# A change to a kernel

A Trainium2 kernel in raw Bass. Each change is traced through the code before it is run; then its result is given, and at the end why.

## The inputs

From the reference program:

~~~python
kernel_name = 'mk_gnn_ffn_d4_gnn_r32_24a8f5'
~~~

The reference program's inputs, by name, type and shape:

~~~text
x: float32 [3125, 256]
src: int32 [50000]
dst: int32 [50000]
edge_attr_64: float32 [50000, 64]
L0_gnn_W_fc: float32 [256, 256]
L0_gnn_W_e: float32 [64, 256]
L0_gnn_attn_h: float32 [8, 32]
L0_gnn_attn_e: float32 [8, 32]
L0_gnn_attn_t: float32 [8, 32]
L0_gnn_bias: float32 [8, 32]
L0_ffn_Wr: float32 [256, 8]
L0_ffn_br: float32 [8]
L0_ffn_W1: float32 [8, 256, 256]
L0_ffn_b1: float32 [8, 256]
L0_ffn_g1: float32 [8, 256]
L0_ffn_be1: float32 [8, 256]
L0_ffn_m1: float32 [8, 256]
L0_ffn_v1: float32 [8, 256]
L0_ffn_W2: float32 [8, 256, 256]
L0_ffn_b2: float32 [8, 256]
L0_ffn_g2: float32 [8, 256]
L0_ffn_be2: float32 [8, 256]
L0_ffn_m2: float32 [8, 256]
L0_ffn_v2: float32 [8, 256]
L0_ffn_Wo: float32 [8, 256, 256]
L0_ffn_bo: float32 [8, 256]
L1_gnn_Wq: float32 [256, 256]
L1_gnn_bq: float32 [256]
L1_gnn_Wk: float32 [256, 256]
L1_gnn_bk: float32 [256]
L1_gnn_Wv: float32 [256, 256]
L1_gnn_bv: float32 [256]
L1_gnn_Ws: float32 [256, 256]
L1_gnn_bs: float32 [256]
L1_gnn_Wl: float32 [3, 256, 256]
L1_gnn_bl: float32 [3, 256]
L1_gnn_Wr: float32 [3, 256, 256]
L1_gnn_gamma: float32 [3, 256]
L1_gnn_beta: float32 [3, 256]
L1_gnn_alpha_res: float32 []
L1_ffn_Wg: float32 [256, 8]
L1_ffn_bg: float32 [8]
L1_ffn_bias: float32 [8]
L1_ffn_W1: float32 [8, 256, 512]
L1_ffn_b1: float32 [8, 512]
L1_ffn_W2: float32 [8, 512, 256]
L1_ffn_b2: float32 [8, 256]
L2_gnn_W: float32 [256, 256]
L2_gnn_att_src: float32 [4, 64]
L2_gnn_att_dst: float32 [4, 64]
L2_gnn_bias: float32 [256]
L2_ffn_router_w: float32 [8, 256]
L2_ffn_w1: float32 [8, 256, 256]
L2_ffn_b1: float32 [8, 256]
L2_ffn_w2: float32 [8, 256, 256]
L2_ffn_b2: float32 [8, 256]
L3_gnn_W_in: float32 [256, 256]
L3_gnn_b_in: float32 [256]
L3_gnn_W_u0: float32 [320, 256]
L3_gnn_b_u0: float32 [256]
L3_gnn_W_u1: float32 [320, 256]
L3_gnn_b_u1: float32 [256]
L3_gnn_W_ro: float32 [256, 256]
L3_gnn_b_ro: float32 [256]
L3_ffn_W_fx: float32 [256, 512]
L3_ffn_b_fx: float32 [512]
L3_ffn_W_x: float32 [256, 512]
L3_ffn_b_x: float32 [512]
L3_ffn_W_slice: float32 [64, 64]
L3_ffn_b_slice: float32 [64]
L3_ffn_W_q: float32 [64, 64]
L3_ffn_W_k: float32 [64, 64]
L3_ffn_W_v: float32 [64, 64]
L3_ffn_W_out: float32 [512, 256]
L3_ffn_b_out: float32 [256]
L3_ffn_temperature: float32 [1, 8, 1, 1]
~~~

## The kernel

This version passes the check below. Parts that the changes do not touch are left out, as marked.

~~~python
from contextlib import ExitStack
import numpy as np
import concourse.bass as bass
from concourse import mybir
ALU = mybir.AluOpType
ACT = mybir.ActivationFunctionType
F32 = mybir.dt.float32
BF16 = mybir.dt.bfloat16
I32 = mybir.dt.int32
U32 = mybir.dt.uint32
AX_X = mybir.AxisListType.X
ds = bass.ds
P = 128
N = 3125
NT = -(-N // P)
NP_ = NT * P
E = 50000
D = 256
KD = D // P
EA = 64
STEPS = 416
GROUPS = 4
SPG = STEPS // GROUPS
SLOTS = STEPS * P
ROWS = -(-E // P) + 1
# ... lines 26 to 28 left out
NE = 8
CH = 5
TOK = CH * P
assert STEPS >= ROWS - 1 + NT - 1 and NT % CH == 0
# ... lines 33 to 40 stand in the diff
        self.eng, self.sem, self.at = eng, sem, start
    def then(self, ins):
        ins.then_inc(self.sem, 1)
        self.at = self.at + 1
        return ins
    def wait(self):
        self.eng.wait_ge(self.sem, self.at)
    def link(self, ins):
        self.then(ins)
        self.wait()
# ... lines 51 to 55 left out
    def sem(self, name):
        s = self.nc.alloc_semaphore(name + "_" + str(self.nc.next_id()))
        self.sems.append(s)
        return s
    def sb(self, name, shape, dt):
        return self.ctx.enter_context(self.nc.sbuf_tensor(name + "_" + str(self.nc.next_id()), shape, dt))
    def ps(self, name, shape, dt=F32):
        return self.ctx.enter_context(self.nc.psum_tensor(name + "_" + str(self.nc.next_id()), shape, dt))
# ... lines 64 to 70 left out
def edge_steps(nc, g):
    with Phase(nc) as ph:
        sb, ps, sem = ph.sb, ph.ps, ph.sem
# ... lines 74 to 77 left out
        ones = sb("ones", [P, P], F32)
# ... lines 79 to 82 left out
        rows = sb("rows", [P, 2, NT], F32)
        span = sb("span", [P, NT], F32)
        nst = sb("nst", [P, NT], F32)
        cum = sb("cum", [P, NT], F32)
        first = sb("first", [P, NT], F32)
        base = sb("base", [P, NT + 1], F32)
# ... lines 89 to 97 left out
        zero_rows = sb("zero_rows", [P, D], F32)
        cnt_ps = ps("cnt_ps", [P, NT + 1])
        loaded, consts, counted, summed, done, own, stored, gown = (
            sem(x) for x in ("loaded", "consts", "counted", "summed", "done", "own", "stored", "gown"))
        with nc.Block() as block:
            @block.sync
            def _(sp):
                sp.dma_start(dst_i[:], g.ins["dst_grid"]).then_inc(loaded, 16)
                sp.wait_ge(done, 1)
                with nc.allow_non_contiguous_dma("step tables of 4-byte elements"):
                    sp.dma_start(g.row_dram.rearrange("(g p) -> p g", g=GROUPS), g.row_b[:]).then_inc(stored, 16)
                    sp.dma_start(g.tile_dram.rearrange("(g p) -> p g", g=GROUPS), tile_i[:]).then_inc(stored, 16)
                sp.wait_ge(stored, 32)
                sp.dma_start(g.row_row[:], g.row_dram.rearrange("(a n) -> a n", a=1)).then_inc(stored, 16)
# ... lines 112 to 118 stand in the diff
                o.then(nc.gpsimd.memset(ones[:], 1.0))
                o.then(nc.gpsimd.memset(g.ident[:], 0.0))
                o.then(nc.gpsimd.memset(g.identb[:], 0.0))
# ... lines 122 to 131 left out
            def _(dve):
                o = Order(dve, own)
                v = nc.vector
                dve.wait_ge(loaded, 16)
# ... lines 136 to 166 left out
            def _(pe):
                pe.wait_ge(counted, 1)
                nc.tensor.matmul(cnt_ps[:], ones[0:ER, :], cnt[:], start=True, stop=True).then_inc(summed, 1)
def slot_tables(nc, g):
    with Phase(nc) as ph:
        sb, ps, sem = ph.sb, ph.ps, ph.sem
# ... lines 173 to 184 left out
        turned = ps("turned", [P, 2, 512])
        loaded, own, tabbed, turn, taken, sent, sames, fr, loc_out = (sem(x) for x in (
            "loaded", "own", "tabbed", "turn", "taken", "sent", "sames", "fr", "loc_out"))
# ... lines 188 to 190 left out
            def _(pool):
                for q in range(GROUPS):
                    nc.gpsimd.indirect_dma_start(
                        out=ids_i[:, q, :, :].rearrange("p c l -> p (c l)"), out_offset=None, in_=g.ins["ids"],
                        in_offset=bass.IndirectOffsetOnAxis(ap=g.row_b[:, q:q + 1], axis=0)).then_inc(loaded, 16)
# ... lines 196 to 261 left out
def by_partition(ap):
    return ap.rearrange("(k p) c -> p k c", p=P)
# ... lines 264 to 270 left out
def node_rows(nc, g, srcs, w_drams, cols, bias, sinks, ln=False, xn=None, xt=None, relu_add=None):
    S = len(srcs)
# ... lines 273 to 277 left out
        sb, ps, sem = ph.sb, ph.ps, ph.sem
        w = sb("w", [P, S, KD, max(cols, 8)], F32)
        brow = sb("brow", [P, max(cols, 8)], F32)
        rows = sb("rows", [P, 2 * CH, D], F32) if ln and xn is None else None
# ... lines 282 to 287 left out
        ps_t = ps("ps_t", [P, 4, 512])
        ps_o = ps("ps_o", [P, 4, 512])
        w_in, own, rows_set, var_set, std_set, turned, taken, multiplied, summed, evacuated, stored = (sem(x) for x in (
            "w_in", "own", "rows_set", "var_set", "std_set", "turned", "taken", "multiplied", "summed", "evacuated", "stored"))
        loads = 16 * (len(w_drams) + (1 if bias is not None else 0))
# ... lines 293 to 423 left out
def loaded(nc, engine, row, at, n, top):
    _, values = nc.values_load_multi_w_load_instructions(
        row[0:1, ds(at, n)], engines=(engine,), min_val=0, max_val=top,
        skip_runtime_bounds_check_because="the step tables are clamped to this range where they are made")
    return values
class Ring:
    def __init__(self, nc, ph, g, name, width):
        self.nc, self.g = nc, g
        self.rows = ph.sb(f"{name}_rows", [P, W, width], F32)
        self.got = [ph.sem(f"{name}_got{b}") for b in range(Q)]
    def program(self, pool, table, used, at, kept=None):
        for n in range(STEPS // Q):
            if n >= Q:
                pool.wait_ge(used, at(n - Q))
                if kept is not None:
                    pool.wait_ge(kept[n % Q], 16 * (n // Q))
            for j in range(Q):
                self.nc.gpsimd.indirect_dma_start(
                    out=self.rows[:, (n % Q) * Q + j, :], out_offset=None, in_=table,
                    in_offset=bass.IndirectOffsetOnAxis(ap=self.g.src_a[:, n * Q + j:n * Q + j + 1], axis=0)
                ).then_inc(self.got[n % Q], 16)
def edge_sum(nc, g, table, acc, extra, heads=0):
    X = extra.shape[2] if extra is not None else 0
    C = D + X
    with Phase(nc) as ph:
        sb, ps, sem = ph.sb, ph.ps, ph.sem
# ... lines 450 to 465 stand in the diff
                    b = n % Q
                    if n >= Q:
                        sp.wait_ge(msg_set, n - Q + 1)
                    sp.dma_start(ring.rows[:, b * Q:(b + 1) * Q, :].rearrange("p j d -> p (j d)"), g.slot_rows[n]
                                 ).then_inc(ring.got[b], 16)
            @block.vector
            def _(dve):
                v = nc.vector
                v.memset(acc[:, :, 0:C], 0.0).then_inc(zeroed, 1)
                v.memset(odd[:], 0.0).then_inc(zeroed, 1)
                dve.wait_ge(zeroed, 2)
                dve.sem_inc(added, 8)
                def prepare(i, b):
# ... lines 479 to 491 stand in the diff
                        n = b * Q + j
                        dve.wait_ge(summed, i * W + n + 9)
                        dve.wait_ge(added, i * W + n + 7)
                        to = (odd if j % 2 else acc)[:, ds(tiles[j], 1), 0:C].rearrange("p a c -> p (a c)")
# ... lines 496 to 507 stand in the diff
                dve.wait_ge(added, STEPS + 8)
# ... lines 509 to 520 stand in the diff
                with nc.tensor.Fori(0, LOOPS) as i:
                    for b in range(Q):
                        pe.wait_ge(sel_set, i * Q + b + 1)
                        if X:
                            pe.wait_ge(extra_set, i * Q + b + 1)
                            pe.wait_ge(msg_set, i * Q + b + 1)
                        else:
                            pe.wait_ge(ring.got[b], i * share + share)
                        for j in range(Q):
                            n = b * Q + j
                            rhs = msg[:, b % 2, j, :] if X else ring.rows[:, n, :]
                            pe.wait_ge(added, i * W + n + 1)
                            nc.tensor.matmul(ps_a[:, n % 8, 0:C], sel[:, b % 2, j, :], rhs, start=True, stop=True).then_inc(summed, 1)
def edge_logits(nc, g, table, width, node_cols, logits, value0, key0, second=None, attr_w=None, dot_scale=None):
    C = node_cols.shape[2]
    H = logits.shape[2]
    with Phase(nc) as ph:
        sb, ps, sem = ph.sb, ph.ps, ph.sem
        ring = Ring(nc, ph, g, "logit", width)
# ... lines 540 to 548 left out
        sel_set, made, read, own = (sem(x) for x in ("sel_set", "made", "read", "own"))
# ... lines 550 to 555 left out
            def _(pool):
                ring.program(pool, table, read, lambda n: n + 3, kept)
# ... lines 558 to 571 left out
            def _(act):
                for n in range(STEPS // Q):
                    b = n % Q
                    act.wait_ge(ring.got[b], (n // Q) * 64 + 64)
                    act.dma_start(g.slot_rows[n].rearrange("p (j d) -> p j d", d=D),
                                  ring.rows[:, b * Q:(b + 1) * Q, value0:value0 + D]).then_inc(kept[b], 16)
                for b in range(Q):
                    act.wait_ge(kept[b], LOOPS * 16)
# ... lines 580 to 608 left out
                def body(i, more):
                    for b in range(Q):
                        if b + 1 < Q:
                            select(i, b + 1)
                        elif more:
                            select(i + 1, 0)
                        combine(i, b)
# ... lines 616 to 636 left out
def segment_max(nc, g, logits, maxima, H):
    C = {8: 16, 4: 32, 1: 104}[H]
    CH_, L = C * H, STEPS // C
    S = L * P
    B4 = -(-L // 4)
    with Phase(nc) as ph:
        sb, ps, sem = ph.sb, ph.ps, ph.sem
# ... lines 644 to 648 left out
        through = sb("through", [CH_, 2], F32)
# ... lines 650 to 654 left out
        ps_c = ps("ps_c", [P, 512])
        ps_s = ps("ps_s", [P, 512])
        cut_in, own, laid, turned, kept, ended, lined, carried, begun, topped, back, taken = (sem(x) for x in (
            "cut_in", "own", "laid", "turned", "kept", "ended", "lined", "carried", "begun", "topped", "back", "taken"))
        with nc.Block() as block:
            @block.sync
            def _(sp):
                for c in range(C):
                    at = g.cut_slots[c * S:c * S + S + 1]
                    sp.dma_start(cut[c * H:(c + 1) * H, :], at.partition_broadcast(H)).then_inc(cut_in, 16)
                sp.wait_ge(cut_in, 16 * C)
# ... lines 666 to 734 left out
def bulk(nc, steps, loads=()):
    with Phase(nc) as ph:
        turn, loaded = ph.sem("turn"), ph.sem("loaded")
        with nc.Block() as block:
            @block.sync
            def _(sp):
                for out, in_ in loads:
                    sp.dma_start(out, in_).then_inc(loaded, 16)
                if loads:
                    sp.wait_ge(loaded, 16 * len(loads))
            @block.vector
            def _(dve):
                if loads:
                    dve.wait_ge(loaded, 16 * len(loads))
                for n, (who, make) in enumerate(steps):
                    if who == "v":
                        if n:
                            dve.wait_ge(turn, n)
                        make(nc.vector).then_inc(turn, 1)
            @block.scalar
            def _(act):
                if loads:
                    act.wait_ge(loaded, 16 * len(loads))
                for n, (who, make) in enumerate(steps):
                    if who == "a":
                        if n:
                            act.wait_ge(turn, n)
                        make(nc.scalar).then_inc(turn, 1)
def experts(nc, g, xt, hidden, w_last, b_last, wts):
    L = len(hidden)
# ... lines 765 to 773 left out
    at = {k: n for n, k in enumerate(inner)}
# ... lines 775 to 778 left out
        sb, ps, sem = ph.sb, ph.ps, ph.sem
        ws = [sb(f"w{l}", [P, NE, dims[l] // P, dims[l + 1]], F32) for l in range(L + 1)]
        hid = [sb(f"hid{l}", [P, 2, dims[l + 1] // P, TOK], F32) for l in range(L)]
        b_out = sb("b_out", [P, NE, D], F32)
        wc = sb("wc", [P, CH, NE], F32)
        part = sb("part", [P, CH, D], F32)
        shift = sb("shift", [P, CH, D], F32)
        y = sb("y", [P, CH, D], F32)
        ps_h = ps("ps_h", [P, 4, 512])
        ps_y = ps("ps_y", [P, 4, 512])
        w_in = [sem(f"w_in{e}") for e in range(NE)]
        b_in, made, shaped, made_y, added, stored, wc_in, own, shifted = (sem(x) for x in (
            "b_in", "made", "shaped", "made_y", "added", "stored", "wc_in", "own", "shifted"))
        with nc.Block() as block:
            @block.sync
            def _(sp):
                for e in range(NE):
                    for l in range(L + 1):
                        wd = hidden[l][0] if l < L else w_last
                        sp.dma_start(ws[l][:, e, :, :], by_partition(wd[e])).then_inc(w_in[e], 16)
                for e in range(NE):
                    sp.dma_start(b_out[:, e, :], b_last[e].partition_broadcast(P)).then_inc(b_in, 16)
                for e in range(NE):
                    sp.wait_ge(w_in[e], 16 * (L + 1))
# ... lines 803 to 894 left out
            def _(sp):
                for to, of in pairs:
                    sp.dma_start(to, of).then_inc(out, 16)
                sp.wait_ge(out, 16 * len(pairs))
# ... lines 899 to 902 left out
        sb = ph.sb
# ... lines 904 to 926 left out
        edge_sum(nc, g, None, acc, logits, heads=8)
        bias = sb("bias", [P, D], F32)
# ... lines 929 to 939 left out
    bc = lambda a: a.unsqueeze(2).broadcast_to([P, NT, NE])
# ... lines 941 to 946 left out
def ffn0(nc, g):
    with Phase(nc) as ph:
        sb = ph.sb
        xt = sb("xt", [P, KD, NP_], F32)
        w = sb("w", [P, NT, NE], F32)
        top, tot = sb("top", [P, NT], F32), sb("tot", [P, NT], F32)
        vec = [sb(f"vec{q}", [P, 5, NE, KD], F32) for q in range(2)]
        node_rows(nc, g, [g.x], [(g.ins["L0_ffn_Wr"], 0, 0)], NE, g.ins["L0_ffn_br"], [(0, NE, w, None)], ln=True, xt=xt)
        steps = softmax8(w[:], top[:], tot[:])
# ... lines 956 to 962 left out
                      ("v", lambda v, b=b, ga=ga: v.tensor_mul(b, b, ga)),
                      ("v", lambda v, b=b, be=be: v.tensor_add(b, b, be))]
        bulk(nc, steps, loads=[(vec[q][:], (g.ins["L0_ffn_vec1"], g.ins["L0_ffn_vec2"])[q]) for q in range(2)])
# ... lines 966 to 978 stand in the diff
        steps = [("v", lambda v: v.tensor_copy(iota[:], g.lane[:, 0:NE]))]
        for r in rows:
            steps.append(("v", lambda v, r=r: v.tensor_tensor(w[:], w[:], across(r[:]), ALU.add)))
        def largest(of, top, hot):
            return [("v", lambda v: v.tensor_reduce(top[:], of, AX_X, ALU.max)),
                    ("v", lambda v: v.tensor_tensor(eq[:], of, bc(top[:]), ALU.is_lt)),
                    ("v", lambda v: v.tensor_scalar(eq[:], eq[:], 100.0, None, ALU.mult)),
                    ("v", lambda v: v.tensor_tensor(eq[:], eq[:], across(iota[:]), ALU.add)),
                    ("v", lambda v: v.tensor_reduce(idx[:], eq[:], AX_X, ALU.min)),
                    ("v", lambda v: v.tensor_tensor(hot[:], across(iota[:]), bc(idx[:]), ALU.is_equal))]
# ... lines 989 to 1004 stand in the diff
        h = sb("h", [P, NT, D], F32)
        acc = sb("acc", [P, NT, AC], F32)
        extra = sb("extra", [P, STEPS, 2], F32)
        with Phase(nc) as p2:
# ... lines 1009 to 1011 left out
            with Phase(nc) as p3:
                k = p3.sb("k", [P, NT, D], F32)
                v_ = acc[:, :, 0:D]
                node_rows(nc, g, [g.x], [(g.ins["L1_gnn_Wq"], 0, 0), (g.ins["L1_gnn_Wk"], 0, D), (g.ins["L1_gnn_Wv"], 0, 2 * D), (g.ins["L1_gnn_Ws"], 0, 3 * D)],
                          4 * D, g.ins["L1_gnn_b"], [(0, D, q, None), (D, 2 * D, k, g.tab_kv[:, 0:D]), (2 * D, 3 * D, v_, g.tab_kv[:, D:2 * D]), (3 * D, 4 * D, h, None)],
                          ln=True)
# ... lines 1018 to 1022 left out
        edge_sum(nc, g, None, acc, extra, heads=1)
# ... lines 1024 to 1029 left out
        rows = lambda a: a.unsqueeze(1).broadcast_to([P, NT, D])
        bulk(nc, [("v", lambda v: v.tensor_scalar(den, den, 1e-20, None, ALU.max)),
# ... lines 1032 to 1040 left out
             loads=[(al[:, 0:1], row_bc(g.ins["L1_gnn_alpha_res"])), (gam[:].rearrange("p l d -> p (l d)"), row_bc(g.ins["L1_gnn_gamma"])),
# ... lines 1042 to 1049 left out
                      ("v", lambda v: v.tensor_scalar(h[:], h[:], al[:, 1:2], None, ALU.mult)),
                      ("v", lambda v: v.scalar_tensor_tensor(h[:], z[:], al[:, 0:1], h[:], ALU.mult, ALU.add)),
                      ("v", lambda v: v.tensor_scalar(h[:], h[:], 0.0, None, ALU.max))])
        bulk(nc, [("v", lambda v: v.tensor_add(g.x[:], g.x[:], h[:]))])
# ... lines 1054 to 1066 stand in the diff
        hw = sb("hw", [P, NT, D], F32)
        cols = sb("cols", [P, NT, 8], F32)
        a_s = sb("a_s", [P, NT, 4], F32)
        extra = sb("extra", [P, STEPS, 9], F32)
        adst, loop = cols[:, :, 0:4], cols[:, :, 4:8]
        with Phase(nc) as p2:
# ... lines 1073 to 1075 left out
            bulk(nc, head_dots(hw[:], ats[:], tmp[:], a_s[:], 4) + head_dots(hw[:], atd[:], tmp[:], adst, 4) + [
                ("v", lambda v: v.tensor_add(loop, a_s[:], adst)),
                ("v", lambda v: v.scalar_tensor_tensor(loop, loop, 0.2, loop, ALU.mult, ALU.max))],
                loads=[(ats[:], row_bc(g.ins["L2_gnn_att_src"])), (atd[:], row_bc(g.ins["L2_gnn_att_dst"]))])
# ... lines 1080 to 1093 left out
        edge_sum(nc, g, None, acc, extra, heads=4)
        bias = sb("bias", [P, D], F32)
        none = sb("none", [P, NT, 1], F32)
        feat, den, shf, has = acc[:, :, 0:D], acc[:, :, D:D + 4], acc[:, :, D + 4:D + 8], acc[:, :, D + 8:D + 9]
        own = lambda a: a.rearrange("p t (h d) -> p t h d", h=4)
        wide = lambda a: a.unsqueeze(3).broadcast_to([P, NT, 4, 64])
        end = sb("end", [P, NT, 1], F32)
        bulk(nc, [("v", lambda v: v.tensor_scalar(none[:], has, 0.5, None, ALU.is_lt)),
# ... lines 1102 to 1112 left out
                  ("v", lambda v: v.tensor_tensor(own(feat), own(feat), wide(den), ALU.mult)),
                  ("v", lambda v: v.tensor_add(g.x[:], g.x[:], feat)),
                  ("v", lambda v: v.tensor_tensor(g.x[:], g.x[:], bias[:].unsqueeze(1).broadcast_to([P, NT, D]), ALU.add))],
             loads=[(bias[:], row_bc(g.ins["L2_gnn_bias"]))])
# ... lines 1117 to 1130 stand in the diff
        ring = Ring(nc, ph, g, "max", D)
        w = sb("w", [EA, D], F32)
        att = sb("att", [EA, W, P], F32)
        same = sb("same", [P, Q, GP], BF16)
        msg = sb("msg", [P, W, D], F32)
        run = sb("run", [P, Q, KD, GP], F32)
        back = sb("back", [P, W, D], F32)
        ps_e = ps("ps_e", [P, 2, 512])
        ps_t = ps("ps_t", [P, 2, KD, 512])
# ... lines 1140 to 1142 left out
        stored = [sem(f"stored{b}") for b in range(Q)]
        w_in, zeroed, made, mixed, turned, ran, returned, taken = (sem(x) for x in (
            "w_in", "zeroed", "made", "mixed", "turned", "ran", "returned", "taken"))
        with nc.Block() as block:
            @block.gpsimd
            def _(pool):
                ring.program(pool, table, mixed, lambda n: 2 * n + 4)
            @block.sync
            def _(sp):
                sp.dma_start(w[:], w_dram).then_inc(w_in, 16)
# ... lines 1153 to 1177 left out
                def turn(i, b):
                    pe.wait_ge(ran, i * 8 + 2 * b + 6)
                    pe.wait_ge(mixed, i * 8 + 2 * b + 4)
                    for c in range(KD):
                        for j in range(Q):
                            ins = t.transpose(ps_t[:, b % 2, c, j * P:(j + 1) * P], msg[:, b * Q + j, c * P:(c + 1) * P], g.ident[:])
                        ins.then_inc(turned, 1)
# ... lines 1185 to 1266 left out
        sb, sem = ph.sb, ph.sem
        top = sb("top", [P, NT, D], F32)
        found = [sem(f"found{q}") for q in range(CH)]
        added = sem("added")
        with nc.Block() as block:
            @block.gpsimd
            def _(pool):
                for n in range(NT):
                    nc.gpsimd.indirect_dma_start(
                        out=top[:, n, :], out_offset=None, in_=g.seg_rows,
                        in_offset=bass.IndirectOffsetOnAxis(ap=g.seg_end[:, n:n + 1], axis=0)).then_inc(found[n // CH], 16)
            @block.vector
            def _(dve):
                for q in range(CH):
                    dve.wait_ge(found[q], CH * 16)
                    at = hv[:, q * CH:(q + 1) * CH, :]
                    nc.vector.tensor_tensor(at, at, top[:, q * CH:(q + 1) * CH, :], ALU.add).then_inc(added, 1)
def gnn3(nc, g):
    with Phase(nc) as ph:
        sb = ph.sb
# ... lines 1287 to 1293 left out
def ffn3(nc, g):
    H, G, C = 8, 64, 64
    M = H // 2
    HF = TOK // 2
    with Phase(nc) as ph:
        sb = ph.sb
# ... lines 1300 to 1310 left out
    sb = ph.sb
    xt = sb("xt", [P, KD, NP_], F32)
# ... lines 1313 to 1318 left out
    node_rows(nc, g, [g.x], [], 0, None, [], ln=True, xt=xt)
    with Phase(nc) as p2:
        made, zed = p2.sem("made"), p2.sem("zed")
        with nc.Block() as block:
            @block.gpsimd
            def _(pool):
                nc.gpsimd.memset(wsl[:], 0.0).then_inc(zed, 1)
                nc.gpsimd.memset(tok[:], 0.0).then_inc(zed, 1)
                nc.gpsimd.iota(real[:], [[P, NT]], 0, 1, allow_small_or_imprecise_dtypes=True).then_inc(made, 1)
# ... lines 1328 to 1336 left out
        sb, ps, sem = p2.sb, p2.ps, p2.sem
# ... lines 1338 to 1342 left out
        top, tot = sb("top", [P, 2, H], F32), sb("tot", [P, 2, H], F32)
# ... lines 1344 to 1347 left out
        ps_t = ps("ps_t", [P, 1, 512])
        ps_s = ps("ps_s", [P, 2, 512])
        ones, xc_in, mid, midded, lmade, lread, zset, eset, wset, fmade, fset, tmade, ttaken, smade, sread, own = (
            sem(x) for x in ("ones", "xc_in", "mid", "midded", "lmade", "lread", "zset", "eset", "wset", "fmade", "fset",
                             "tmade", "ttaken", "smade", "sread", "own"))
# ... lines 1353 to 1460 left out
    sb, ps, sem = ph.sb, ph.ps, ph.sem
# ... lines 1462 to 1468 left out
    at = sb("at", [G, H, G], F32)
    att = sb("att", [G, H, G], F32)
    top, tot = sb("top", [G, H], F32), sb("tot", [G, H], F32)
    ost = sb("ost", [C, H, P], F32)
    pss = [ps(f"ps{n}", [P, 512]) for n in range(8)]
    w_in, own, pe_own = sem("w_in"), sem("own"), sem("pe_own")
    flat = lambda a: a.rearrange("p h g -> p (h g)")
    with nc.Block() as block:
        @block.sync
        def _(sp):
            for t, s_ in ((wq[:], g.ins["L3_ffn_W_q"]), (wk[:], g.ins["L3_ffn_W_k"]), (wv[:], g.ins["L3_ffn_W_v"]),
                          (wout[:], g.ins["L3_ffn_W_out"].rearrange("(h c) d -> c h d", c=C))):
                sp.dma_start(t, s_).then_inc(w_in, 16)
            sp.wait_ge(w_in, 64)
# ... lines 1483 to 1519 left out
        def _(act):
            act.wait_ge(own, 12)
            nc.scalar.activation(at[:], at[:], ACT.Exp).then_inc(own, 1)
# ... lines 1523 to 1554 left out
def slices_out(nc, g, ph, wt, mix, M):
    sb, ps, sem = ph.sb, ph.ps, ph.sem
    wc = sb("wc", [P, M, TOK], F32)
    bias = sb("bias", [P, D], F32)
    ps_o = ps("ps_o", [P, 4, 512])
    b_in, laid, made, added, biased = (sem(x) for x in ("b_in", "laid", "made", "added", "biased"))
    with nc.Block() as block:
        @block.sync
        def _(sp):
            sp.dma_start(bias[:], row_bc(g.ins["L3_ffn_b_out"])).then_inc(b_in, 16)
            sp.wait_ge(b_in, 16)
        @block.scalar
        def _(act):
            with nc.scalar.Fori(0, NT // CH) as i:
                act.wait_ge(made, i * CH)
                nc.scalar.activation(wc[:], wt[:, :, ds(i * TOK, TOK)], ACT.Copy).then_inc(laid, 1)
        @block.tensor
        def _(pe):
            with nc.tensor.Fori(0, NT // CH) as i:
                pe.wait_ge(laid, i + 1)
                for t in range(CH):
                    pe.wait_ge(added, i * CH + max(t - 3, 0))
                    for m in range(M):
                        ins = nc.tensor.matmul(ps_o[:, t % 4, 0:D], wc[:, m, t * P:(t + 1) * P], mix[:, m, :],
                                               start=m == 0, stop=m == M - 1)
                    ins.then_inc(made, 1)
        @block.vector
        def _(dve):
# ... lines 1583 to 1586 left out
            with nc.vector.Fori(0, NT // CH) as i:
                for t in range(CH):
                    dve.wait_ge(made, i * CH + t + 1)
                    xs = g.x[:, ds(i * CH + t, 1), :].rearrange("p a d -> p (a d)")
                    v.tensor_tensor(xs, xs, ps_o[:, t % 4, 0:D], ALU.add).then_inc(added, 1)
STAGES = [gnn0, ffn0, gnn1, ffn1, gnn2, ffn2, gnn3, ffn3]
def build(nc, ins, out, first=0, last=8):
    g = Net()
    g.ins = ins
    def dram(name, shape, dt=F32):
        return nc.dram_tensor(name, shape, dt, kind="Internal").ap()
    with ExitStack() as ctx:
        def sb(name, shape, dt=F32):
            return ctx.enter_context(nc.sbuf_tensor(name, shape, dt))
# ... lines 1601 to 1605 left out
        g.cut_slots = dram("cut_slots", [SLOTS + 1], BF16)
        g.tab = dram("tab", [NP_, D])
        g.seg_rows = dram("seg_rows", [SLOTS + P, D])
        g.tab_kv = dram("tab_kv", [NP_, 2 * D])
# ... lines 1610 to 1615 stand in the diff
        g.slot1 = sb("slot1", [P, STEPS])
        g.pidx = sb("pidx", [P, 1])
        g.seg_end = sb("seg_end", [P, NT], I32)
        g.row_row = sb("row_row", [1, STEPS], I32)
# ... lines 1620 to 1624 left out
        g.loc_a = sb("loc_a", [P, STEPS])
# ... lines 1626 to 1633 left out
                def _(sp):
                    sp.dma_start(g.x[:], tile_rows(g.ins["x_in"])).then_inc(xin, 16)
                    sp.wait_ge(xin, 16)
# ... lines 1637 to 1674 left out
    ins = {k[3:]: nc.dram_tensor(k, a.shape, mybir.dt.from_np(a.dtype), kind="ExternalInput").ap()
           for k, a in arrays.items()}
# ... lines 1677 to 1680 left out
~~~

## The check

Each version is built for the chip and then run in the instruction-level simulator with its race detector on. The run must end, and the outputs must be finite and agree with the reference within bounds. A version can fail by a data race, a semaphore race, a deadlock, NaN or inf, wrong values, a read of memory that it has not written, or a refusal by the build. The simulator fills memory that was never written with NaN and refuses most reads of bytes that still belong to an earlier tile.

## Change 1, to the kernel above

~~~diff
--- before.py
+++ after.py
@@ -33,8 +33,10 @@
 AC = 272
 W = 16
 Q = 4
+ES = 57
 LOOPS = STEPS // W
 GP = Q * P
+assert ES >= (2 * NP_ + NE * (P - 1)) // P and ES % 3 == 0
 assert STEPS % W == 0 and W == 4 * Q
 class Order:
     def __init__(self, eng, sem, start=0):
@@ -112,7 +114,9 @@
                 sp.dma_start(g.tile_row[:], g.tile_dram.rearrange("(a n) -> a n", a=1)).then_inc(stored, 16)
                 sp.wait_ge(consts, 2)
                 sp.dma_start(g.seg_rows[SLOTS:SLOTS + P, :], zero_rows[:]).then_inc(stored, 16)
-                sp.wait_ge(stored, 80)
+                for n in range(ES):
+                    sp.dma_start(g.moe_x[n * P:(n + 1) * P, :], zero_rows[:]).then_inc(stored, 16)
+                sp.wait_ge(stored, 80 + 16 * ES)
             @block.gpsimd
             def _(pool):
                 o = Order(pool, gown)
@@ -450,16 +454,26 @@
         ring = Ring(nc, ph, g, "edge", D)
         odd = sb("odd", [P, NT, C], F32)
         sel = sb("sel", [P, 2, Q, P], F32)
+        far = sb("far", [P, 2, Q, P], F32) if X else None
         msg = sb("msg", [P, 2, Q, C], F32) if X else None
         ps_a = ps("ps_a", [P, 8, 512])
-        zeroed, sel_set, extra_set, msg_set, summed, added = (sem(x) for x in (
-            "zeroed", "sel_set", "extra_set", "msg_set", "summed", "added"))
+        zeroed, sel_set, extra_set, msg_set, summed, added, far_set = (sem(x) for x in (
+            "zeroed", "sel_set", "extra_set", "msg_set", "summed", "added", "far_set"))
         share = 16 if table is None else 64
         with nc.Block() as block:
             @block.gpsimd
             def _(pool):
                 if table is not None:
                     ring.program(pool, table, summed, lambda n: n * Q + Q + 8)
+                for n in range(STEPS // Q if table is None else 0):
+                    b = n % Q
+                    pool.wait_ge(ring.got[b], (n // Q) * share + share)
+                    pool.wait_ge(summed, n * Q + 4)
+                    nc.gpsimd.tensor_tensor(
+                        msg[:, b % 2, :, 0:D].rearrange("p j (h d) -> p j h d", h=heads),
+                        ring.rows[:, b * Q:(b + 1) * Q, :].rearrange("p j (h d) -> p j h d", h=heads),
+                        extra[:, n * Q:n * Q + Q, 0:heads].unsqueeze(3).broadcast_to([P, Q, heads, D // heads]),
+                        ALU.mult).then_inc(msg_set, 1)
             @block.sync
             def _(sp):
                 for n in range(STEPS // Q if table is None else 0):
@@ -479,13 +493,6 @@
                     at = ds(i * W + b * Q, Q)
                     v.tensor_tensor(sel[:, b % 2, :, :], g.lane[:].unsqueeze(1).broadcast_to([P, Q, P]),
                                     g.loc_a[:, at].unsqueeze(2).broadcast_to([P, Q, P]), ALU.is_equal).then_inc(sel_set, 1)
-                    if X:
-                        dve.wait_ge(ring.got[b], i * share + share)
-                        v.tensor_tensor(
-                            msg[:, b % 2, :, 0:D].rearrange("p j (h d) -> p j h d", h=heads),
-                            ring.rows[:, b * Q:(b + 1) * Q, :].rearrange("p j (h d) -> p j h d", h=heads),
-                            extra[:, at, 0:heads].unsqueeze(3).broadcast_to([P, Q, heads, D // heads]),
-                            ALU.mult).then_inc(msg_set, 1)
                 def add(i, b):
                     tiles = loaded(nc, mybir.EngineType.DVE, g.tile_row, i * W + b * Q, Q, NT - 1)
                     for j in range(Q):
@@ -496,12 +503,14 @@
                         v.tensor_tensor(to, to, ps_a[:, n % 8, 0:C], ALU.add).then_inc(added, 1)
                 def body(i, more):
                     for b in range(Q):
-                        if b + 1 < Q:
-                            prepare(i, b + 1)
-                        elif more:
-                            prepare(i + 1, 0)
+                        if not X:
+                            if b + 1 < Q:
+                                prepare(i, b + 1)
+                            elif more:
+                                prepare(i + 1, 0)
                         add(i, b)
-                prepare(0, 0)
+                if not X:
+                    prepare(0, 0)
                 with nc.vector.Fori(0, LOOPS - 1) as i:
                     body(i, True)
                 body(LOOPS - 1, False)
@@ -509,12 +518,22 @@
                 v.tensor_tensor(acc[:, :, 0:C], acc[:, :, 0:C], odd[:], ALU.add).then_inc(zeroed, 1)
             @block.scalar
             def _(act):
+                def measure(n):
+                    if n >= 2:
+                        act.wait_ge(sel_set, n - 1)
+                    for j in range(Q):
+                        ins = nc.scalar.activation(far[:, n % 2, j, :], g.lane[:], ACT.Abs, scale=-1.0,
+                                                   bias=g.loc_a[:, n * Q + j:n * Q + j + 1])
+                    ins.then_inc(far_set, 1)
                 if X:
-                    with nc.scalar.Fori(0, LOOPS) as i:
-                        for b in range(Q):
-                            act.wait_ge(summed, i * W + b * Q + 4)
-                            nc.scalar.activation(msg[:, b % 2, :, D:C], extra[:, ds(i * W + b * Q, Q), :],
-                                                 ACT.Copy).then_inc(extra_set, 1)
+                    measure(0)
+                    for n in range(STEPS // Q):
+                        if n + 1 < STEPS // Q:
+                            measure(n + 1)
+                        act.wait_ge(summed, n * Q + 4)
+                        nc.scalar.activation(msg[:, n % 2, :, D:C], extra[:, n * Q:n * Q + Q, :], ACT.Copy).then_inc(extra_set, 1)
+                        act.wait_ge(far_set, n + 1)
+                        nc.scalar.activation(sel[:, n % 2, :, :], far[:, n % 2, :, :], ACT.Relu, scale=-1.0, bias=1.0).then_inc(sel_set, 1)
             @block.tensor
             def _(pe):
                 pe.sem_inc(summed, 8)
@@ -966,13 +985,12 @@
         experts(nc, g, xt, [(g.ins["L0_ffn_W1"], ACT.Relu, vec[0][:, 1, :, :], vec[0][:, 0, :, :]),
                             (g.ins["L0_ffn_W2"], ACT.Relu, vec[1][:, 1, :, :], vec[1][:, 0, :, :])],
                 g.ins["L0_ffn_Wo"], g.ins["L0_ffn_bo"], w)
-def top2(nc, g, w, bias_rows=()):
+def top2(nc, g, w, oh, oh2, w0, w1, bias_rows=()):
     with Phase(nc) as ph:
         sb = ph.sb
         iota = sb("iota", [P, NE], F32)
-        eq, oh, rest = (sb(n, [P, NT, NE], F32) for n in ("eq", "oh", "rest"))
-        oh2 = sb("oh2", [P, NT, NE], F32)
-        m1, m2, idx, w0 = (sb(n, [P, NT], F32) for n in ("m1", "m2", "idx", "w0"))
+        eq, rest = (sb(n, [P, NT, NE], F32) for n in ("eq", "rest"))
+        m1, idx = (sb(n, [P, NT], F32) for n in ("m1", "idx"))
         rows = [sb(f"row{n}", [P, NE], F32) for n in range(len(bias_rows))]
         bc = lambda a: a.unsqueeze(2).broadcast_to([P, NT, NE])
         across = lambda a: a.unsqueeze(1).broadcast_to([P, NT, NE])
@@ -989,16 +1007,242 @@
         steps += largest(w[:], m1, oh)
         steps += [("v", lambda v: v.tensor_scalar(rest[:], oh[:], -BIG, None, ALU.mult)),
                   ("v", lambda v: v.tensor_tensor(rest[:], rest[:], w[:], ALU.add))]
-        steps += largest(rest[:], m2, oh2)
-        steps += [("v", lambda v: v.tensor_sub(m2[:], m2[:], m1[:])),
-                  ("a", lambda a: a.activation(m2[:], m2[:], ACT.Exp)),
-                  ("v", lambda v: v.tensor_scalar(w0[:], m2[:], 1.0, None, ALU.add)),
+        steps += largest(rest[:], w1, oh2)
+        steps += [("v", lambda v: v.tensor_sub(w1[:], w1[:], m1[:])),
+                  ("a", lambda a: a.activation(w1[:], w1[:], ACT.Exp)),
+                  ("v", lambda v: v.tensor_scalar(w0[:], w1[:], 1.0, None, ALU.add)),
                   ("v", lambda v: v.reciprocal(w0[:], w0[:])),
-                  ("v", lambda v: v.tensor_mul(m2[:], m2[:], w0[:])),
-                  ("v", lambda v: v.tensor_tensor(oh[:], oh[:], bc(w0[:]), ALU.mult)),
-                  ("v", lambda v: v.tensor_tensor(oh2[:], oh2[:], bc(m2[:]), ALU.mult)),
-                  ("v", lambda v: v.tensor_add(w[:], oh[:], oh2[:]))]
+                  ("v", lambda v: v.tensor_mul(w1[:], w1[:], w0[:]))]
         bulk(nc, steps, loads=[(r[:], row_bc(d)) for r, d in zip(rows, bias_rows)])
+def assign_slots(nc, g, oh, oh2, slot, eid):
+    with Phase(nc) as ph:
+        sb, ps, sem = ph.sb, ph.ps, ph.sem
+        before, ones = sb("before", [P, P], F32), sb("ones", [P, P], F32)
+        picked = sb("picked", [P, NT, NE], F32)
+        keep, tot, cum = (sb(n, [P, NE, NT], F32) for n in ("keep", "tot", "cum"))
+        many_i = sb("many_i", [P, NE], I32)
+        many, end, base = (sb(n, [P, NE], F32) for n in ("many", "end", "base"))
+        place, part = (sb(n, [P, NT, NE], F32) for n in ("place", "part"))
+        slot_f = sb("slot_f", [P, 2, NT], F32)
+        past = sb("past", [1, ES + 3, NE], F32)
+        eid_f = sb("eid_f", [1, ES + 3], F32)
+        ps_r, ps_c = ps("ps_r", [P, 512]), ps("ps_c", [P, 512])
+        own, chosen, counted = sem("own"), sem("chosen"), sem("counted")
+        flat = lambda a: a.rearrange("p a b -> p (a b)")
+        with nc.Block() as block:
+            @block.vector
+            def _(dve):
+                v = nc.vector
+                o = Order(dve, own)
+                o.then(v.tensor_scalar(before[:], g.lane[:], g.pidx[:], None, ALU.is_gt))
+                o.then(v.memset(ones[:], 1.0))
+                o.link(v.tensor_add(picked[:], oh[:], oh2[:]))
+                dve.sem_inc(chosen, 1)
+                o.link(v.memset(keep[:], 1.0))
+                o.link(v.memset(keep[:, :, 0:1], 0.0))
+                dve.wait_ge(counted, 1)
+                o.link(v.tensor_copy(tot[:], ps_c[:, 0:NT * NE].rearrange("p (t e) -> p e t", e=NE)))
+                o.link(v.tensor_tensor_scan(flat(cum[:]), flat(keep[:]), flat(tot[:]), 0.0, ALU.mult, ALU.add))
+                o.then(v.tensor_sub(tot[:], cum[:], tot[:]))
+                o.link(v.tensor_scalar(many_i[:], cum[:, :, NT - 1], float(P - 1), None, ALU.add))
+                o.link(v.tensor_scalar(many_i[:], many_i[:], 7, None, ALU.arith_shift_right))
+                o.link(v.tensor_copy(many[:], many_i[:]))
+                o.link(v.tensor_tensor_scan(end[:], ones[:, 0:NE], many[:], 0.0, ALU.mult, ALU.add))
+                o.then(v.tensor_sub(base[:], end[:], many[:]))
+                o.link(v.tensor_tensor(past[:], end[0:1, :].unsqueeze(1).broadcast_to([1, ES + 3, NE]),
+                                       g.lane[0:1, 0:ES + 3].unsqueeze(2).broadcast_to([1, ES + 3, NE]), ALU.is_le))
+                o.then(v.tensor_reduce(eid_f[:], past[:], AX_X, ALU.add))
+                o.link(v.scalar_tensor_tensor(cum[:], base[:].unsqueeze(2).broadcast_to([P, NE, NT]), float(P), tot[:], ALU.mult, ALU.add))
+                o.then(v.tensor_scalar(eid[:], eid_f[:], float(NE - 1), None, ALU.min))
+                o.link(v.tensor_tensor(place[:], ps_r[:, 0:NT * NE].rearrange("p (t e) -> p t e", e=NE),
+                                       cum[:].rearrange("p e t -> p t e"), ALU.add))
+                for c, hot in enumerate((oh, oh2)):
+                    o.link(v.tensor_tensor(part[:], place[:], hot[:], ALU.mult))
+                    o.link(v.tensor_reduce(slot_f[:, c, :], part[:], AX_X, ALU.add))
+                o.then(v.tensor_copy(slot[:], slot_f[:]))
+            @block.tensor
+            def _(pe):
+                pe.wait_ge(chosen, 1)
+                nc.tensor.matmul(ps_c[:, 0:NT * NE], ones[:], picked[:].rearrange("p t e -> p (t e)"), start=True, stop=True)
+                nc.tensor.matmul(ps_r[:, 0:NT * NE], before[:], picked[:].rearrange("p t e -> p (t e)"), start=True, stop=True
+                                 ).then_inc(counted, 1)
+def routed_experts(nc, g, xn, w_first, func, b1, w_last, b_last, slot, eid, w0, w1, skip=False):
+    F = w_first.shape[2]
+    M = F // P
+    R = 3
+    with Phase(nc) as ph:
+        sb, ps, sem = ph.sb, ph.ps, ph.sem
+        wf = sb("wf", [P, R, KD, F], F32)
+        wl = sb("wl", [P, NE, M, D], F32)
+        b_out = sb("b_out", [P, NE, D], F32)
+        xs = sb("xs", [P, R, D], F32)
+        xs_t = sb("xs_t", [P, R, KD, P], F32)
+        hid = sb("hid", [P, R, M, P], F32)
+        y = sb("y", [P, R, D], F32)
+        back = sb("back", [P, CH, 2, D], F32)
+        ps_t = ps("ps_t", [P, 4, 256])
+        ps_h = ps("ps_h", [P, R, 512])
+        ps_y = ps("ps_y", [P, 4, 256])
+        xs_in = [sem(f"xs_in{b}") for b in range(R)]
+        wf_in = [sem(f"wf_in{b}") for b in range(R)]
+        out = [sem(f"out{b}") for b in range(R)]
+        found = [sem(f"found{b}") for b in range(CH)]
+        w_in, placed, turned, taken, made, shaped, made_y, added, mixed = (sem(x) for x in (
+            "w_in", "placed", "turned", "taken", "made", "shaped", "made_y", "added", "mixed"))
+        LOADS = 16 * (2 * NE + 1)
+        def at(i, j):
+            return (i, j) if j < R else (i + 1, j - R)
+        with nc.Block() as block:
+            @block.gpsimd
+            def _(pool):
+                for c in range(2):
+                    for t in range(NT):
+                        nc.gpsimd.indirect_dma_start(
+                            out=g.moe_x, out_offset=bass.IndirectOffsetOnAxis(ap=slot[:, c, t:t + 1], axis=0),
+                            in_=xn[:, t, :], in_offset=None).then_inc(placed, 16)
+                for b in range(R):
+                    pool.wait_ge(out[b], 16 * (ES // R))
+                for t in range(NT):
+                    if t >= CH:
+                        pool.wait_ge(mixed, 2 * (t - CH) + 2)
+                    for c in range(2):
+                        nc.gpsimd.indirect_dma_start(
+                            out=back[:, t % CH, c, :], out_offset=None, in_=g.moe_y,
+                            in_offset=bass.IndirectOffsetOnAxis(ap=slot[:, c, t:t + 1], axis=0)).then_inc(found[t % CH], 16)
+            @block.sync
+            def _(sp):
+                for e in range(NE):
+                    sp.dma_start(wl[:, e, :, :], by_partition(w_last[e])).then_inc(w_in, 16)
+                for e in range(NE):
+                    sp.dma_start(b_out[:, e, :], b_last[e].partition_broadcast(P)).then_inc(w_in, 16)
+                sp.dma_start(b1[0], b1[1]).then_inc(w_in, 16)
+                sp.wait_ge(w_in, LOADS)
+                sp.wait_ge(placed, 16 * 2 * NT)
+                def load(i, j):
+                    sp.dma_start(xs[:, j, :], g.moe_x[ds((i * R + j) * P, P), :]).then_inc(xs_in[j], 16)
+                def load_first(j, e):
+                    sp.dma_start(wf[:, j, :, :], w_first[ds(e, 1), :, :].rearrange("a (k p) c -> p (a k) c", p=P)).then_inc(wf_in[j], 16)
+                es = loaded(nc, mybir.EngineType.SP, eid, 0, R, NE - 1)
+                for j in range(R):
+                    load(0, j)
+                    load_first(j, es[j])
+                with nc.sync.Fori(0, ES // R - 1) as i:
+                    es = loaded(nc, mybir.EngineType.SP, eid, i * R + R, R, NE - 1)
+                    for j in range(R):
+                        sp.wait_ge(turned, i * R + j + 1)
+                        load(i + 1, j)
+                        sp.wait_ge(made, i * R + j + 1 + R)
+                        load_first(j, es[j])
+                        sp.wait_ge(added, i * R + j + 1 + R)
+                        sp.dma_start(g.moe_y[ds((i * R + j) * P, P), :], y[:, j, :]).then_inc(out[j], 16)
+                for j in range(R):
+                    n = ES - R + j
+                    sp.wait_ge(added, n + 1 + R)
+                    sp.dma_start(g.moe_y[n * P:(n + 1) * P, :], y[:, j, :]).then_inc(out[j], 16)
+                for b in range(R):
+                    sp.wait_ge(out[b], 16 * (ES // R))
+            @block.tensor
+            def _(pe):
+                pe.sem_inc(made, R)
+                pe.sem_inc(made_y, R)
+                def turn(i, j):
+                    i, j = at(i, j)
+                    pe.wait_ge(xs_in[j], i * 16 + 16)
+                    pe.wait_ge(taken, i * R + j + 1)
+                    for k in range(KD):
+                        ins = nc.tensor.transpose(ps_t[:, j, k * P:(k + 1) * P], xs[:, j, k * P:(k + 1) * P], g.ident[:])
+                    ins.then_inc(turned, 1)
+                def first(i, j):
+                    i, j = at(i, j)
+                    pe.wait_ge(wf_in[j], i * 16 + 16)
+                    pe.wait_ge(taken, i * R + j + 1 + R)
+                    pe.wait_ge(shaped, i * R + j + 1)
+                    for m in range(M):
+                        for k in range(KD):
+                            ins = nc.tensor.matmul(ps_h[:, j, m * P:(m + 1) * P],
+                                                   wf[:, j, k, m * P:(m + 1) * P],
+                                                   xs_t[:, j, k, :], start=k == 0, stop=k == KD - 1)
+                    ins.then_inc(made, 1)
+                def last(i, j, e):
+                    pe.wait_ge(shaped, i * R + j + 1 + R)
+                    pe.wait_ge(added, i * R + j + 1)
+                    for m in range(M):
+                        ins = nc.tensor.matmul(ps_y[:, j, :], hid[:, j, m, :],
+                                               wl[:, ds(e, 1), m, :].rearrange("p a c -> p (a c)"), start=m == 0, stop=m == M - 1)
+                    ins.then_inc(made_y, 1)
+                def body(i, more):
+                    es = loaded(nc, mybir.EngineType.PE, eid, i * R, R, NE - 1)
+                    for j in range(R):
+                        if more or j + 2 < R:
+                            turn(i, j + 2)
+                        if more or j + 1 < R:
+                            first(i, j + 1)
+                        last(i, j, es[j])
+                pe.wait_ge(w_in, LOADS)
+                turn(0, 0)
+                turn(0, 1)
+                first(0, 0)
+                with nc.tensor.Fori(0, ES // R - 1) as i:
+                    body(i, True)
+                body(ES // R - 1, False)
+            @block.scalar
+            def _(act):
+                a = nc.scalar
+                act.sem_inc(taken, R)
+                act.sem_inc(shaped, R)
+                def take(i, j):
+                    i, j = at(i, j)
+                    act.wait_ge(turned, i * R + j + 1)
+                    act.wait_ge(made, i * R + j + 1)
+                    a.activation(xs_t[:, j, :, :].rearrange("p k n -> p (k n)"), ps_t[:, j, :], ACT.Copy).then_inc(taken, 1)
+                def shape(i, j, e):
+                    i, j = at(i, j)
+                    act.wait_ge(made, i * R + j + 1 + R)
+                    act.wait_ge(made_y, i * R + j + 1)
+                    for m in range(M):
+                        ins = a.activation(hid[:, j, m, :], ps_h[:, j, m * P:(m + 1) * P], func,
+                                           bias=b1[0][:, ds(e, 1), m:m + 1].rearrange("p a c -> p (a c)"))
+                    ins.then_inc(shaped, 1)
+                def body(i, more):
+                    es = loaded(nc, mybir.EngineType.Activation, eid, i * R, R + 1, NE - 1)
+                    for j in range(R):
+                        if more or j + 2 < R:
+                            take(i, j + 2)
+                        if more or j + 1 < R:
+                            shape(i, j + 1, es[j + 1])
+                act.wait_ge(w_in, LOADS)
+                take(0, 0)
+                take(0, 1)
+                shape(0, 0, loaded(nc, mybir.EngineType.Activation, eid, 0, 1, NE - 1)[0])
+                with nc.scalar.Fori(0, ES // R - 1) as i:
+                    body(i, True)
+                body(ES // R - 1, False)
+            @block.vector
+            def _(dve):
+                v = nc.vector
+                dve.sem_inc(added, R)
+                if skip:
+                    dve.wait_ge(placed, 16 * 2 * NT)
+                    v.tensor_add(g.x[:], g.x[:], xn[:]).then_inc(mixed, 1)
+                    dve.wait_ge(mixed, 1)
+                    dve.sem_inc(mixed, 1)
+                else:
+                    dve.sem_inc(mixed, 2)
+                dve.wait_ge(w_in, LOADS)
+                with nc.vector.Fori(0, ES // R) as i:
+                    es = loaded(nc, mybir.EngineType.DVE, eid, i * R, R, NE - 1)
+                    for j in range(R):
+                        dve.wait_ge(made_y, i * R + j + 1 + R)
+                        dve.wait_ge(out[j], i * 16)
+                        v.tensor_tensor(y[:, j, :], ps_y[:, j, :], b_out[:, ds(es[j], 1), :].rearrange("p a c -> p (a c)"),
+                                        ALU.add).then_inc(added, 1)
+                for t in range(NT):
+                    dve.wait_ge(found[t % CH], 32 * (t // CH) + 32)
+                    for c, by in enumerate((w0, w1)):
+                        if c:
+                            dve.wait_ge(mixed, 2 * t + 3)
+                        v.scalar_tensor_tensor(g.x[:, t, :], back[:, t % CH, c, :], by[:, t:t + 1], g.x[:, t, :], ALU.mult, ALU.add
+                                               ).then_inc(mixed, 1)
 def gnn1(nc, g):
     with Phase(nc) as ph:
         sb = ph.sb
@@ -1054,13 +1298,16 @@
 def ffn1(nc, g):
     with Phase(nc) as ph:
         sb = ph.sb
-        xt = sb("xt", [P, KD, NP_], F32)
-        w = sb("w", [P, NT, NE], F32)
         b1 = sb("b1", [P, NE, 4], F32)
-        node_rows(nc, g, [g.x], [(g.ins["L1_ffn_Wg"], 0, 0)], NE, None, [(0, NE, w, None)], ln=True, xt=xt)
-        top2(nc, g, w, (g.ins["L1_ffn_bg"], g.ins["L1_ffn_bias"]))
-        bulk(nc, [("v", lambda v: v.tensor_copy(b1[:], b1[:]))], loads=[(b1[:], g.ins["L1_ffn_b1"])])
-        experts(nc, g, xt, [(g.ins["L1_ffn_W1"], ACT.Relu, None, b1)], g.ins["L1_ffn_W2"], g.ins["L1_ffn_b2"], w)
+        xn = sb("xn", [P, NT, D], F32)
+        w, oh, oh2 = (sb(n, [P, NT, NE], F32) for n in ("w", "oh", "oh2"))
+        w0, w1 = sb("w0", [P, NT], F32), sb("w1", [P, NT], F32)
+        slot, eid = sb("slot", [P, 2, NT], I32), sb("eid", [1, ES + 3], I32)
+        node_rows(nc, g, [g.x], [(g.ins["L1_ffn_Wg"], 0, 0)], NE, None, [(0, NE, w, None)], ln=True, xn=xn)
+        top2(nc, g, w, oh, oh2, w0, w1, (g.ins["L1_ffn_bg"], g.ins["L1_ffn_bias"]))
+        assign_slots(nc, g, oh, oh2, slot, eid)
+        routed_experts(nc, g, xn, g.ins["L1_ffn_W1"], ACT.Relu, (b1[:], g.ins["L1_ffn_b1"]), g.ins["L1_ffn_W2"], g.ins["L1_ffn_b2"],
+                       slot, eid, w0, w1)
 def gnn2(nc, g):
     with Phase(nc) as ph:
         sb = ph.sb
@@ -1117,14 +1364,16 @@
 def ffn2(nc, g):
     with Phase(nc) as ph:
         sb = ph.sb
-        xt = sb("xt", [P, KD, NP_], F32)
-        w = sb("w", [P, NT, NE], F32)
         b1 = sb("b1", [P, NE, KD], F32)
         xn = sb("xn", [P, NT, D], F32)
-        node_rows(nc, g, [g.x], [(g.ins["L2_ffn_router_w"], 0, 0)], NE, None, [(0, NE, w, None)], ln=True, xt=xt, xn=xn)
-        top2(nc, g, w)
-        bulk(nc, [("v", lambda v: v.tensor_add(g.x[:], g.x[:], xn[:]))], loads=[(b1[:], g.ins["L2_ffn_b1"])])
-        experts(nc, g, xt, [(g.ins["L2_ffn_w1"], ACT.Gelu, None, b1)], g.ins["L2_ffn_w2"], g.ins["L2_ffn_b2"], w)
+        w, oh, oh2 = (sb(n, [P, NT, NE], F32) for n in ("w", "oh", "oh2"))
+        w0, w1 = sb("w0", [P, NT], F32), sb("w1", [P, NT], F32)
+        slot, eid = sb("slot", [P, 2, NT], I32), sb("eid", [1, ES + 3], I32)
+        node_rows(nc, g, [g.x], [(g.ins["L2_ffn_router_w"], 0, 0)], NE, None, [(0, NE, w, None)], ln=True, xn=xn)
+        top2(nc, g, w, oh, oh2, w0, w1)
+        assign_slots(nc, g, oh, oh2, slot, eid)
+        routed_experts(nc, g, xn, g.ins["L2_ffn_w1"], ACT.Gelu, (b1[:], g.ins["L2_ffn_b1"]), g.ins["L2_ffn_w2"], g.ins["L2_ffn_b2"],
+                       slot, eid, w0, w1, skip=True)
 def edge_max(nc, g, table, w_dram, hv):
     with Phase(nc) as ph:
         sb, ps, sem = ph.sb, ph.ps, ph.sem
@@ -1610,6 +1859,8 @@
         g.tab8 = dram("tab8", [NP_, D + 8])
         g.tab4 = dram("tab4", [NP_, D + 4])
         g.slot_rows = dram("slot_rows", [STEPS // Q, P, Q * D])
+        g.moe_x = dram("moe_x", [ES * P, D])
+        g.moe_y = dram("moe_y", [ES * P, D])
         g.ident = sb("ident", [P, P])
         g.identb = sb("identb", [P, P], BF16)
         g.lane = sb("lane", [P, P])
~~~

### Trace

**1. The hunks, in order.**
- Constants: `ES = 57`, with `ES % 3 == 0`.
- `edge_steps`: 57 stores of `zero_rows` into `moe_x`; the final wait on `stored` becomes `80 + 16 * ES`.
- `edge_sum`: new buffer `far` and semaphore `far_set`. With X, the msg product moves to Pool and the selection to ACT; DVE keeps only `add`.
- `top2`: its outputs become `oh, oh2, w0, w1`; the mixing of `w` goes.
- `assign_slots`: new; two PSUM banks, semaphores `own, chosen, counted`, outputs `slot, eid`.
- `routed_experts`: new; scatter, three-slot ring over 57 blocks, gather through `back` with 5 slots; PSUM `ps_t`, `ps_h`, `ps_y`.
- `ffn1`, `ffn2`: call these. `build`: DRAM `moe_x`, `moe_y`.

**2. ES and the zeroing.** NP_ = 25 * 128 = 3200, so (6400 + 8 * 127) // 128 = 7416 // 128 = 57. The worst sum of rounded-up expert counts is 57 blocks, and 57 = 3 * 19. `stored` gets 5 + 57 DMAs, 80 + 912 in all, as awaited. `zero_rows` is guarded by `sp.wait_ge(consts, 2)`, which stands before the new loop. Closed.

**3. edge_sum with X.** Can Pool overwrite msg that PE still reads? PE starts with `pe.sem_inc(summed, 8)`. Group n waits `summed >= 4n + 4`: n = 0 and 1 pass at once, n = 2 needs 12, which is the four matmuls of group 0. The last, n = 103, needs 416, which is groups 0 to 101. The parity slot is free each time.

ACT's `sel` writes use the same wait. `measure(n)` waits `sel_set >= n - 1`: at n = 2 that is 1, the Relu of group 0, so `far[0]` is free. `measure(n + 1)` is issued before Relu n and needs `sel_set >= n`, which is Relu n - 1, already issued. No cycle.

SP reloads `ring.rows` on `msg_set >= n - Q + 1`, now Pool's increment after its read; Pool waits on `ring.got[b]`. Pool's operands are all SBUF: `msg`, `ring.rows`, `extra`. The value relu(1 - |loc - lane|) is 1 on equality and 0 for other integers. PE takes `sel_set` from ACT alone when X holds. This hunk holds up.

**4. assign_slots.** `before[p, m] = lane[m] > p`, so `ps_r` counts earlier partitions; `ps_c` holds totals per tile. The scan with keep = 0 at t = 0 restarts per expert. `many_i` is (count + 127) >> 7, `end` an inclusive and `base` an exclusive sum. `eid` counts the ends at or below the block number, clamped to 7. `slot` = 128 * base + tile prefix + row prefix, unique for each pick. Each link waits for every earlier `own` increment. ACT's largest `eid` read, in trip 18, is entries 54 to 57 of 60. In bounds.

**5. The ring's counts in routed_experts.** `made`, `taken`, `shaped`, `made_y` and `added` start at 3. `first` of block n waits `taken >= n + 4`, which is take n. `last` waits `shaped >= n + 4`. Slot reuse waits n + 1, which is the operation on n - 3. SP's first trip: load(1, 0) after turn 0, its weights after first 0, its store after add 0. PE at j = 1 needs only load(1, 0) for block 3. At j = 2 block 4 needs load(1, 1), which SP issues after add 0. Trip 17 issues the turns of 54 and 55 and first 54; the static trip 18 finishes 55 and 56. No deadlock.

**6. PSUM banks.** `ps_t = ps("ps_t", [P, 4, 256])`: a slot is 256 fp32 = 1 KiB, so slots 0 and 1 share one 2 KiB bank, and slot 2 lies in the next. Question: can PE write slot 1 while ACT reads slot 0?

PE runs `turn(0, 0)`, then `turn(0, 1)`. The second waits `xs_in[1] >= 16` and `taken >= 2`, and `act.sem_inc(taken, R)` already gave 3. ACT's take(0) waits `turned >= 1` and `made >= 1`, with `made` at 3 from the start. So after the first turn, take(0) reads bytes 0 to 1023 of the bank while the transpose into bytes 1024 to 2047 may run. Nothing orders them.

The Trainium skill's page on PSUM states that TensorE writing and another engine reading one bank and quadrant at once is a `PSUM_COLLISION`, even at disjoint columns.

`ps_y` repeats it: `last` of block 1 waits `added >= 2` (start value 3) and `shaped >= 5`, while DVE reads slot 0 after `made_y >= 4`. Block 1 writes slot 1 of the same bank with no wait on DVE's add of block 0. In a middle trip, block 31 (j = 1) waits `added >= 32`, adds 0 to 28 only, while block 30 (j = 0) may still be being read. `ps_h`, with 512 fp32 per slot, has a bank for each slot.

**7. The gather tail.** DVE begins with `dve.sem_inc(mixed, 2)`; the skip form also reaches 2. Row t raises it by 2, so row 0 is finished at 4; DVE's own `dve.wait_ge(mixed, 2 * t + 3)` agrees with a start of 2.

Pool waits `pool.wait_ge(mixed, 2 * (t - CH) + 2)`. At t = 5 that is 2, met before any row is mixed. The gather for t = 5 writes `back[:, 0, ...]`, which DVE reads for row 0. At t = 6 the value 4 shows row 0 done, yet slot 1 belongs to row 1. At t = 24 the value 40 shows rows up to 18, while slot 4 is row 19's. Every reuse is one row short: a data race on `back`.

The same lead touches `found[0]`: DVE's wait for 32 can be met partly by the gathers of t = 5, while those of t = 0 are still landing. The skill's DMA page warns of two DMAs in flight sharing one semaphore in this way. So a semaphore race stands beside the data race.

**8. Remaining places.** The 50 scatters into `moe_x` are mutually unordered, but slots are unique, and `placed >= 800` gates the loads. Pool waits on all `out[b]` at 16 * 19 before reading `moe_y`, and every block of it is written. In `ffn2`, `moe_x` holds finite older rows in unused slots. PSUM takes 2 + 3 + 2 = 7 banks. The skip add on `g.x` is awaited by `mixed >= 1` before the rest. These hold.

**9. Weighing.** Deadlock, space and wrong indices did not appear. Two ordering faults stand. The shared banks of `ps_t` and `ps_y` are met first, in ffn1's block loop, if the check looks by bank. The slot reuse in `back`, one row too early, follows in the same phase and needs no bank rule: no wait separates the t = 5 gather from the row 0 read. The semaphore race on `found` is the rival report for that second fault. The forecast is failure by a data race.

Verdict before the run: it fails with a data race (chance of passing: 5 in 100).

### Result

The version failed with a data race.

~~~text
PsumBankConflict: PSUM bank conflict (core 0): PE WRITE(ps_t_21147) and the earlier Activation READ(ps_t_21147) both use PSUM bank 0, partitions 0-31, and nothing orders them: the earlier instruction is Activation instruction #2067 and engine PE is only synchronized with Activation instructions through #2066.
Prior Instruction I-21999 : ACT Activation wait:S[made_21168]>=1 out=[dt.float32@xs_t_21143_set:[[768, 128], [1, 256]]] in=[dt.float32@ps_t_21147_set:[[1024, 128], [1, 256]], 0, 1, 0] func=ActivationFunctionType.Copy  update:S[taken_21167]++1
Current Instruction I-21671 :  PE Matmult wait:S[taken_21167]>=2 out=[dt.float32@ps_t_21147_set+256:[[1024, 128], [1, 128]]] in=[dt.float32@ident_set:[[128, 128], [1, 128]], dt.float32@xs_21142_set+256:[[768, 128], [1, 128]]] start_tensor_calc=True stop_tensor_calc=True is_transpose=True tile_size=(128, 128) tile_position=(0, 0) 
~~~

## Trying a fix

Step 6 found this: the PE transpose waiting `taken>=2` writes `ps_t` slot 1 at offset 256 while Activation #2067 reads slot 0 in bank 0. `ps_y` shares banks likewise. Three full banks for both would total nine. Step 7's early `mixed` count needs two more.

~~~diff
--- before.py
+++ after.py
@@ -1081,7 +1081,7 @@
         y = sb("y", [P, R, D], F32)
         back = sb("back", [P, CH, 2, D], F32)
-        ps_t = ps("ps_t", [P, 4, 256])
+        ps_t = ps("ps_t", [P, R, 512])
         ps_h = ps("ps_h", [P, R, 512])
-        ps_y = ps("ps_y", [P, 4, 256])
+        ps_y = ps("ps_y", [P, 2, 512])
         xs_in = [sem(f"xs_in{b}") for b in range(R)]
         wf_in = [sem(f"wf_in{b}") for b in range(R)]
@@ -1105,5 +1105,5 @@
                 for t in range(NT):
                     if t >= CH:
-                        pool.wait_ge(mixed, 2 * (t - CH) + 2)
+                        pool.wait_ge(mixed, 2 * (t - CH) + 4)
                     for c in range(2):
                         nc.gpsimd.indirect_dma_start(
@@ -1166,7 +1166,7 @@
                 def last(i, j, e):
                     pe.wait_ge(shaped, i * R + j + 1 + R)
-                    pe.wait_ge(added, i * R + j + 1)
+                    pe.wait_ge(added, i * R + R + j // 2)
                     for m in range(M):
-                        ins = nc.tensor.matmul(ps_y[:, j, :], hid[:, j, m, :],
+                        ins = nc.tensor.matmul(ps_y[:, j % 2, 0:D], hid[:, j, m, :],
                                                wl[:, ds(e, 1), m, :].rearrange("p a c -> p (a c)"), start=m == 0, stop=m == M - 1)
                     ins.then_inc(made_y, 1)
@@ -1195,5 +1195,5 @@
                     act.wait_ge(turned, i * R + j + 1)
                     act.wait_ge(made, i * R + j + 1)
-                    a.activation(xs_t[:, j, :, :].rearrange("p k n -> p (k n)"), ps_t[:, j, :], ACT.Copy).then_inc(taken, 1)
+                    a.activation(xs_t[:, j, :, :].rearrange("p k n -> p (k n)"), ps_t[:, j, 0:D], ACT.Copy).then_inc(taken, 1)
                 def shape(i, j, e):
                     i, j = at(i, j)
@@ -1235,5 +1235,5 @@
                         dve.wait_ge(made_y, i * R + j + 1 + R)
                         dve.wait_ge(out[j], i * 16)
-                        v.tensor_tensor(y[:, j, :], ps_y[:, j, :], b_out[:, ds(es[j], 1), :].rearrange("p a c -> p (a c)"),
+                        v.tensor_tensor(y[:, j, :], ps_y[:, j % 2, 0:D], b_out[:, ds(es[j], 1), :].rearrange("p a c -> p (a c)"),
                                         ALU.add).then_inc(added, 1)
                 for t in range(NT):
~~~

`ps_t` takes three banks, `ps_h` three and `ps_y` two: eight, the whole PSUM. In `ps_y`, j = 0 and 2 share a bank, and the new `added` counts 3, 3, 4 above `i * R` cover its previous add. That add needs only earlier stores, so no cycle appears. The later gather wait also closes the `found` race. The risk left is a fault in wrong values or ffn2 that the stop hid. Chance of passing: 84 in 100.

The patched version passed the check.

The run confirms the patch: it passes the check (not run on a chip). It cures the fault by giving each `ps_t` slot a bank and ordering `ps_y` reuse. For j = 0, `last` now waits for the add of the block just before. "That add needs only earlier stores" is false: it also waits `made_y`, which an earlier `last` on PE raises, so there is still no cycle. The `ps_y` and `mixed` hunks were not tested alone; all eight PSUM banks are now taken.

## Why change 1 failed

The deciding rule is in both the message and the Trainium skill's PSUM page: two engines may not be in one bank and quadrant at once, even at disjoint columns. The printed `experts`, which the change replaces in `ffn1` and `ffn2`, gave each slot 512 fp32, a whole bank.

A run on a chip could go wrong: where the two accesses overlap in time, the page reports a `PSUM_COLLISION` and mostly wrong data in the colliding reader.

The trace in hindsight. The forecast was right, and step 6 decided it.

One false phrase, in step 9: "met first, in ffn1's block loop". `turn(0, 1)` stands before `nc.tensor.Fori`, so the reported pair is in the prologue; the message does not say which of ffn1 and ffn2 it is.

Step 7's second fault recounts correctly. The patched version does not have it: `+ 4` makes t = 5 wait until row 0 is mixed, which also keeps the `found[0]` counts apart. No run shown reported that fault.

Step 2 rests on the left-out fill of `zero_rows`, step 3 on the left-out making of `loc_a`.

To carry over. When a change adds a PSUM ring, count the bytes of a slot against the 2 KiB bank. Where slots share a bank and a 32-partition quadrant, any two accesses there by different engines need an order between them, reads included, and not only those to the same slot.
